# Order of the z projection and its Silu against the mixer's output projection and the last convolution tap, on TensorE and ScalarE

A Trainium2 kernel in raw Bass, reviewed for correctness before it was run.

## The reference

~~~python
import numpy as np
import jax
import jax.numpy as jnp
def _softmax(x, axis=-1):
    return jax.nn.softmax(x, axis=axis)
def _gelu(x):
    return jax.nn.gelu(x, approximate=True)
def _silu(x):
    return jax.nn.silu(x)
def _sigmoid(x):
    return jax.nn.sigmoid(x)
def _layernorm(x, axis=-1, eps=1e-05):
    m = jnp.mean(x, axis=axis, keepdims=True)
    v = jnp.var(x, axis=axis, keepdims=True)
    return (x - m) / jnp.sqrt(v + eps)
def _scatter_add(tgt, idx, src, axis=0):
    return tgt.at[idx].add(src)
def _segment_sum(src, seg, n):
    return jax.ops.segment_sum(src, seg, n)
kernel_name = 'mk_adaln_d1_jaxref_r4_ac8eb7'
def setup_inputs(seed: int=0):
    np.random.seed(seed)
    _w = jnp.asarray
    def _L0_attn_setup():
        import jax, jax.numpy as jnp
        import numpy as np
        DIM = 256
        STATE = 64
        HEADS = 8
        EXPAND = 2
        INNER = DIM * EXPAND
        HEAD_DIM = INNER // HEADS
        KERNEL = 4
        B, L = (2, 512)
        EPS = 1e-05
        def _causal_conv(x, conv_w, conv_b):
            x_pad = jnp.pad(x, ((0, 0), (KERNEL - 1, 0), (0, 0)))
            w = conv_w[:, 0, :]
            y = sum((x_pad[:, k:k + x.shape[1], :] * w[:, k] for k in range(KERNEL)))
            return y + conv_b
        def _ssd_scan(x, b, c, dt, a):
            state0 = jnp.zeros((x.shape[0], HEADS, STATE, HEAD_DIM), x.dtype)
            def step(state, inp):
                x_t, b_t, c_t, dt_t = inp
                decay = jnp.exp(dt_t * a)[..., None, None]
                b_bar = dt_t[..., None] * b_t
                state = decay * state + b_bar[..., None] * x_t[:, :, None, :]
                y_t = jnp.einsum('bhn,bhnp->bhp', c_t, state)
                return (state, y_t)
            xs = (x.transpose(1, 0, 2, 3), b.transpose(1, 0, 2, 3), c.transpose(1, 0, 2, 3), dt.transpose(1, 0, 2))
            _, ys = jax.lax.scan(step, state0, xs)
            return ys.transpose(1, 0, 2, 3)
        key = jax.random.key(seed)
        ks = jax.random.split(key, 12)
        s = 0.02
        return {'input_tensor': jax.random.normal(ks[0], (B, L, DIM), jnp.float32), 'Wx': jax.random.normal(ks[1], (INNER, DIM), jnp.float32) * s, 'Wz': jax.random.normal(ks[2], (INNER, DIM), jnp.float32) * s, 'conv_w': jax.random.normal(ks[3], (INNER, 1, KERNEL), jnp.float32) * s, 'conv_b': jnp.zeros((INNER,), jnp.float32), 'Wb': jax.random.normal(ks[4], (HEADS * STATE, INNER), jnp.float32) * s, 'Wc': jax.random.normal(ks[5], (HEADS * STATE, INNER), jnp.float32) * s, 'Wdt': jax.random.normal(ks[6], (HEADS, INNER), jnp.float32) * s, 'b_dt': jnp.zeros((HEADS,), jnp.float32), 'log_a': jnp.log(jnp.full((HEADS,), 0.5, jnp.float32)), 'd_param': jnp.ones((HEADS,), jnp.float32), 'gn_w': jnp.ones((INNER,), jnp.float32), 'gn_b': jnp.zeros((INNER,), jnp.float32), 'Wout': jax.random.normal(ks[7], (DIM, INNER), jnp.float32) * s}
    _L0_attn_in = _L0_attn_setup()
    def _L0_ffn_setup():
        import jax, jax.numpy as jnp
        import numpy as np
        B, S, D, H, F = (4, 1024, 256, 16, 1024)
        CAP = 0.125
        ROPE_BASE = 10000.0
        def rmsnorm(x, g):
            return x * jax.lax.rsqrt(jnp.mean(x * x, -1, keepdims=True) + 1e-06) * g
        def rope(t, pos):
            hd = t.shape[-1]
            inv = 1.0 / ROPE_BASE ** (jnp.arange(0, hd, 2, dtype=jnp.float32) / hd)
            f = pos[:, None, :, None].astype(jnp.float32) * inv
            emb = jnp.concatenate([f, f], axis=-1)
            cos, sin = (jnp.cos(emb), jnp.sin(emb))
            rot = jnp.concatenate([-t[..., hd // 2:], t[..., :hd // 2]], axis=-1)
            return t * cos + rot * sin
        key = jax.random.key(seed)
        ks = jax.random.split(key, 9)
        scale = 0.02
        x = jax.random.normal(ks[0], (B, S, D), jnp.float32)
        causal = jnp.where(jnp.tril(jnp.ones((S, S), bool)), 0.0, -1000000000.0).astype(jnp.float32)
        attention_mask = jnp.broadcast_to(causal[None, None], (B, 1, S, S))
        position_ids = jnp.broadcast_to(jnp.arange(S, dtype=jnp.int32), (B, S))
        return {'x': x, 'attention_mask': attention_mask, 'position_ids': position_ids, 'router_w': jax.random.normal(ks[1], (D, 1), jnp.float32) * scale, 'router_b': jnp.zeros((1,), jnp.float32), 'wq': jax.random.normal(ks[2], (D, D), jnp.float32) * scale, 'wk': jax.random.normal(ks[3], (D, D), jnp.float32) * scale, 'wv': jax.random.normal(ks[4], (D, D), jnp.float32) * scale, 'wo': jax.random.normal(ks[5], (D, D), jnp.float32) * scale, 'w1': jax.random.normal(ks[6], (D, F), jnp.float32) * scale, 'w2': jax.random.normal(ks[7], (F, D), jnp.float32) * scale, 'ln1': jnp.ones((D,), jnp.float32), 'ln2': jnp.ones((D,), jnp.float32)}
    _L0_ffn_in = _L0_ffn_setup()
    _L0_c = _w((lambda *s: np.random.randn(*s).astype(np.float32) * 0.05)(8, 256))
    _L0_wmod = _w((lambda *s: np.random.randn(*s).astype(np.float32) * 0.05)(256, 6 * 256) * 256 ** (-0.5))
    _d = {'L0_attn_input_tensor': _L0_attn_in['input_tensor'], 'L0_attn_Wx': _L0_attn_in['Wx'], 'L0_attn_Wz': _L0_attn_in['Wz'], 'L0_attn_conv_w': _L0_attn_in['conv_w'], 'L0_attn_conv_b': _L0_attn_in['conv_b'], 'L0_attn_Wb': _L0_attn_in['Wb'], 'L0_attn_Wc': _L0_attn_in['Wc'], 'L0_attn_Wdt': _L0_attn_in['Wdt'], 'L0_attn_b_dt': _L0_attn_in['b_dt'], 'L0_attn_log_a': _L0_attn_in['log_a'], 'L0_attn_d_param': _L0_attn_in['d_param'], 'L0_attn_gn_w': _L0_attn_in['gn_w'], 'L0_attn_gn_b': _L0_attn_in['gn_b'], 'L0_attn_Wout': _L0_attn_in['Wout'], 'L0_ffn_attention_mask': _L0_ffn_in['attention_mask'], 'L0_ffn_position_ids': _L0_ffn_in['position_ids'], 'L0_ffn_router_w': _L0_ffn_in['router_w'], 'L0_ffn_router_b': _L0_ffn_in['router_b'], 'L0_ffn_wq': _L0_ffn_in['wq'], 'L0_ffn_wk': _L0_ffn_in['wk'], 'L0_ffn_wv': _L0_ffn_in['wv'], 'L0_ffn_wo': _L0_ffn_in['wo'], 'L0_ffn_w1': _L0_ffn_in['w1'], 'L0_ffn_w2': _L0_ffn_in['w2'], 'L0_ffn_ln1': _L0_ffn_in['ln1'], 'L0_ffn_ln2': _L0_ffn_in['ln2'], 'L0_c': _L0_c, 'L0_wmod': _L0_wmod}
    _x0 = _d['L0_attn_input_tensor']
    _d['L0_attn_input_tensor'] = jax.random.normal(jax.random.fold_in(jax.random.key(seed), 1), (8, 1024, 256), dtype=_x0.dtype)
    del _x0
    return _d
def reference(L0_attn_input_tensor, L0_attn_Wx, L0_attn_Wz, L0_attn_conv_w, L0_attn_conv_b, L0_attn_Wb, L0_attn_Wc, L0_attn_Wdt, L0_attn_b_dt, L0_attn_log_a, L0_attn_d_param, L0_attn_gn_w, L0_attn_gn_b, L0_attn_Wout, L0_ffn_attention_mask, L0_ffn_position_ids, L0_ffn_router_w, L0_ffn_router_b, L0_ffn_wq, L0_ffn_wk, L0_ffn_wv, L0_ffn_wo, L0_ffn_w1, L0_ffn_w2, L0_ffn_ln1, L0_ffn_ln2, L0_c, L0_wmod):
    def _L0_attn_ref(input_tensor, Wx, Wz, conv_w, conv_b, Wb, Wc, Wdt, b_dt, log_a, d_param, gn_w, gn_b, Wout):
        import jax, jax.numpy as jnp
        import numpy as np
        DIM = 256
        STATE = 64
        HEADS = 8
        EXPAND = 2
        INNER = DIM * EXPAND
        HEAD_DIM = INNER // HEADS
        KERNEL = 4
        B, L = (2, 512)
        EPS = 1e-05
        def _causal_conv(x, conv_w, conv_b):
            x_pad = jnp.pad(x, ((0, 0), (KERNEL - 1, 0), (0, 0)))
            w = conv_w[:, 0, :]
            y = sum((x_pad[:, k:k + x.shape[1], :] * w[:, k] for k in range(KERNEL)))
            return y + conv_b
        def _ssd_scan(x, b, c, dt, a):
            state0 = jnp.zeros((x.shape[0], HEADS, STATE, HEAD_DIM), x.dtype)
            def step(state, inp):
                x_t, b_t, c_t, dt_t = inp
                decay = jnp.exp(dt_t * a)[..., None, None]
                b_bar = dt_t[..., None] * b_t
                state = decay * state + b_bar[..., None] * x_t[:, :, None, :]
                y_t = jnp.einsum('bhn,bhnp->bhp', c_t, state)
                return (state, y_t)
            xs = (x.transpose(1, 0, 2, 3), b.transpose(1, 0, 2, 3), c.transpose(1, 0, 2, 3), dt.transpose(1, 0, 2))
            _, ys = jax.lax.scan(step, state0, xs)
            return ys.transpose(1, 0, 2, 3)
        bsz, seq, _ = input_tensor.shape
        x = input_tensor @ Wx.T
        z = input_tensor @ Wz.T
        x = _causal_conv(x, conv_w, conv_b)
        x = jax.nn.silu(x)
        b = (x @ Wb.T).reshape(bsz, seq, HEADS, STATE)
        c = (x @ Wc.T).reshape(bsz, seq, HEADS, STATE)
        dt = jax.nn.softplus(x @ Wdt.T + b_dt)
        xh = x.reshape(bsz, seq, HEADS, HEAD_DIM)
        a = -jnp.exp(log_a)
        y = _ssd_scan(xh, b, c, dt, a)
        y = y + d_param[None, None, :, None] * xh
        yg = y
        mean = yg.mean(axis=(1, 3), keepdims=True)
        var = yg.var(axis=(1, 3), keepdims=True)
        yn = (yg - mean) / jnp.sqrt(var + EPS)
        yn = yn * gn_w.reshape(1, 1, HEADS, HEAD_DIM) + gn_b.reshape(1, 1, HEADS, HEAD_DIM)
        yn = yn.reshape(bsz, seq, INNER)
        out = yn * jax.nn.silu(z)
        return out @ Wout.T
    def _L0_ffn_ref(x, attention_mask, position_ids, router_w, router_b, wq, wk, wv, wo, w1, w2, ln1, ln2):
        import jax, jax.numpy as jnp
        import numpy as np
        B, S, D, H, F = (4, 1024, 256, 16, 1024)
        CAP = 0.125
        ROPE_BASE = 10000.0
        def rmsnorm(x, g):
            return x * jax.lax.rsqrt(jnp.mean(x * x, -1, keepdims=True) + 1e-06) * g
        def rope(t, pos):
            hd = t.shape[-1]
            inv = 1.0 / ROPE_BASE ** (jnp.arange(0, hd, 2, dtype=jnp.float32) / hd)
            f = pos[:, None, :, None].astype(jnp.float32) * inv
            emb = jnp.concatenate([f, f], axis=-1)
            cos, sin = (jnp.cos(emb), jnp.sin(emb))
            rot = jnp.concatenate([-t[..., hd // 2:], t[..., :hd // 2]], axis=-1)
            return t * cos + rot * sin
        b, s, d = x.shape
        hd = d // H
        weights = (x @ router_w)[..., 0] + router_b[0]
        k = int(CAP * s)
        topv, topi = jax.lax.top_k(weights, k)
        thr = topv[:, -1]
        sel_mask = (weights > thr[:, None]).astype(x.dtype)
        kc = k - 1
        sel_idx = jnp.sort(topi[:, :kc], axis=1)
        bidx = jnp.arange(b)[:, None]
        x_sel = x[bidx, sel_idx]
        pos_sel = position_ids[bidx, sel_idx]
        w_sel = weights[bidx, sel_idx]
        m = attention_mask[:, 0]
        m_sel = m[bidx[:, :, None], sel_idx[:, :, None], sel_idx[:, None, :]]
        hn = rmsnorm(x_sel, ln1)
        def heads(t):
            return t.reshape(b, kc, H, hd).transpose(0, 2, 1, 3)
        q = rope(heads(hn @ wq), pos_sel)
        kk = rope(heads(hn @ wk), pos_sel)
        v = heads(hn @ wv)
        sc = jnp.einsum('bhqd,bhkd->bhqk', q, kk) / np.sqrt(hd).astype(np.float32)
        sc = sc + m_sel[:, None]
        a = jax.nn.softmax(sc, axis=-1)
        o = jnp.einsum('bhqk,bhkd->bhqd', a, v).transpose(0, 2, 1, 3).reshape(b, kc, d) @ wo
        x1 = x_sel + o
        x2 = x1 + jax.nn.gelu(rmsnorm(x1, ln2) @ w1) @ w2
        proc = x2 * w_sel[..., None]
        out = jnp.zeros_like(x).at[bidx, sel_idx].set(proc)
        return out + x * (1.0 - sel_mask)[..., None]
    x = L0_attn_input_tensor
    mod = (_silu(L0_c) @ L0_wmod).reshape(L0_c.shape[0], 6, 1, -1)
    sa, ca, ga, sb, cb, gb = (mod[:, 0], mod[:, 1], mod[:, 2], mod[:, 3], mod[:, 4], mod[:, 5])
    ga = (2 * (ga >= 0) - 1) * jnp.maximum(jnp.abs(ga), 0.25)
    gb = (2 * (gb >= 0) - 1) * jnp.maximum(jnp.abs(gb), 0.25)
    h = _layernorm(x, axis=-1) * (1 + ca) + sa
    x = x + ga * _L0_attn_ref(h, L0_attn_Wx, L0_attn_Wz, L0_attn_conv_w, L0_attn_conv_b, L0_attn_Wb, L0_attn_Wc, L0_attn_Wdt, L0_attn_b_dt, L0_attn_log_a, L0_attn_d_param, L0_attn_gn_w, L0_attn_gn_b, L0_attn_Wout)
    h = _layernorm(x, axis=-1) * (1 + cb) + sb
    x = x + gb * _L0_ffn_ref(h, L0_ffn_attention_mask, L0_ffn_position_ids, L0_ffn_router_w, L0_ffn_router_b, L0_ffn_wq, L0_ffn_wk, L0_ffn_wv, L0_ffn_wo, L0_ffn_w1, L0_ffn_w2, L0_ffn_ln1, L0_ffn_ln2)
    return x
_drawn_inputs = setup_inputs
def setup_inputs(seed=0):
    import zlib
    import numpy as np
    out = dict(_drawn_inputs(seed))
    spreads = {'L0_attn_conv_b': (0.0, 0.308),
     'L0_attn_b_dt': (0.0, 0.8),
     'L0_attn_log_a': (-0.6931471824645996, 0.6),
     'L0_attn_d_param': (1.0, 0.6),
     'L0_attn_gn_w': (1.0, 0.6),
     'L0_attn_gn_b': (0.0, 0.8),
     'L0_ffn_ln1': (1.0, 0.6),
     'L0_ffn_ln2': (1.0, 0.6)}
    factors = {'L0_attn_Wx': 8.0,
     'L0_attn_Wz': 2.741,
     'L0_attn_conv_w': 8.0,
     'L0_attn_Wb': 8.0,
     'L0_attn_Wc': 8.0,
     'L0_attn_Wdt': 8.0,
     'L0_attn_Wout': 2.705,
     'L0_ffn_wq': 8.0,
     'L0_ffn_wk': 8.0,
     'L0_ffn_wv': 8.0,
     'L0_ffn_wo': 8.0,
     'L0_ffn_w1': 8.0,
     'L0_ffn_w2': 8.0}
    for name, (base, spread) in spreads.items():
        noise = np.random.default_rng([zlib.crc32(name.encode()), seed]).standard_normal(out[name].shape)
        drawn = base * np.exp(spread * noise) if base else spread * noise
        out[name] = jnp.asarray(drawn.astype(out[name].dtype))
    for name, factor in factors.items():
        out[name] = (out[name] * factor).astype(out[name].dtype)
    return out
~~~

## The kernel before

This version passed the check below.

Parts that the change does not touch are left out, as marked.

~~~python
from contextlib import ExitStack
import concourse.bass as bass
from concourse import mybir
from concourse.alu_op_type import AluOpType as ALU
F32 = mybir.dt.float32
BF16 = mybir.dt.bfloat16
I32 = mybir.dt.int32
U32 = mybir.dt.uint32
ACT = mybir.ActivationFunctionType
AX = mybir.AxisListType
P = 128
NB, L, D = 8, 1024, 256
MB = 4
INNER, HEADS, STATE, TAPS = 512, 8, 64, 4
T = L // P
KD, KC = D // P, INNER // P
HALF = L // 2
NG = 4
ROWS = 3 * NG
FH, HD, F = 16, 16, 1024
KSEL = L // 8
NSEL = KSEL - 1
FT = F // P
EPS = 1e-5
MASKED = -1e30
ROPE_BASE = 10000.0
PI = 3.141592653589793
ROUND = 12582912.0
TWO_PI = (6.28125, 0.0019352436065673828, 6.35732715934e-08)
SD_MOD, SD_MIX, SD_ALL = 11, 13, 17
SP_ALL = 48
DT_FLOOR = 2.0 ** -60
CHAINS = {"A": 4, "V": 9, "D": 7, "S": 3, "G": 20, "R": 45}
PER_BATCH = {}
# ... lines 35 to 61 left out
def adaln_block(nc, x, wxT, wzT, wbT, wcT, wdtT, woT, cols, bdt, loga, mask, pos, rw, rb,
                wqkv, wo, w1, w2, lncols, cT, wmod, out):
    ctx = ExitStack()
    with ctx:
        def sb(name, shape, dt=F32):
            return ctx.enter_context(nc.sbuf_tensor(name, shape, dt))
# ... lines 68 to 72 left out
        def sig(name, per=1):
            sem = ctx.enter_context(nc.semaphore(name))
            PER_BATCH[id(sem)] = per
            return sem
        mod_d = nc.dram_tensor("mod_scratch", (NB, 6 * D), F32, kind="Internal").ap()
        x1_d = nc.dram_tensor("x1_scratch", (L, D), F32, kind="Internal").ap()
# ... lines 79 to 120 left out
        BT = sb("BT", [P, 2, KC, HALF])
        CT = sb("CT", [P, 2, KC, HALF])
        EC = sb("EC", [P, KC * L])
# ... lines 124 to 134 left out
        XB = sb("XB", [P, 2, 2, INNER])
# ... lines 136 to 190 left out
        AT = EC[:, 2048:4096].rearrange("p (h n) -> p h n", h=FH)
# ... lines 192 to 216 left out
        ps = [ctx.enter_context(nc.psum_tensor(f"ps{i}", [P, 512], F32)) for i in range(8)]
        wload = ctx.enter_context(nc.semaphore("first_weights_loaded"))
        wload2 = ctx.enter_context(nc.semaphore("mixer_weights_loaded"))
        fload = ctx.enter_context(nc.semaphore("ffn_weights_loaded"))
        mload = ctx.enter_context(nc.semaphore("mod_head_loaded"))
        cload = ctx.enter_context(nc.semaphore("condition_loaded"))
        aload = ctx.enter_context(nc.semaphore("log_a_loaded"))
        xhead = ctx.enter_context(nc.semaphore("x_head_loaded"))
        wxload = ctx.enter_context(nc.semaphore("wx_loaded"))
        mload2 = ctx.enter_context(nc.semaphore("mod_rest_loaded"))
        setup_pool = ctx.enter_context(nc.semaphore("setup_pool"))
        setup_dve = ctx.enter_context(nc.semaphore("setup_dve"))
        setup_act = ctx.enter_context(nc.semaphore("setup_act"))
        setup_pe = ctx.enter_context(nc.semaphore("setup_pe"))
        mod_stored = ctx.enter_context(nc.semaphore("mod_stored"))
# ... lines 232 to 315 left out
        J_Z, J_DT, J_UT, J_CUM, J_L, J_R, J_EC = 12, 28, 30, 32, 37, 38, 41
        J_H = ((0, 1), (3, 5))
        J_X = ((4, 2, 6, 7), (8, 9, 10, 11))
        J_Z_LAST = J_EC + 8
        def z_job(b, half, m):
            return (J_Z_LAST if b == NB - 1 else J_Z) + half * KC + m
        J_BC = ((20, 21, 22, 23, 24, 25, 26, 27), (29, 31, 33, 34, 35, 36, 39, 40))
# ... lines 323 to 392 left out
        def _(pool):
# ... lines 394 to 473 left out
            def scaled(b, c):
                pool.wait_ge(xt_filled, at(xt_filled, b, c + 1))
                s = xT[:, :, c * P:(c + 1) * P]
                g.tensor_tensor(s, s, cols_s[:, :, 5:6].broadcast_to([P, KC, P]), ALU.mult).then_inc(scaled_ready, 1)
            def decays(b, last):
                scaled(b, 0)
                scaled(b, 1)
                for c in range(1, T - 1):
# ... lines 482 to 487 left out
                    if c in (1, 2):
                        carry_columns(b, 1, (2 * c - 2, 2 * c - 1))
                    if c == 4 and not last:
                        ln_in(b + 1, 0)
                if not last:
                    ln_in(b + 1, 1)
                pool.wait_ge(modrow_loaded, at(modrow_loaded, b, 16))
# ... lines 495 to 535 left out
            def ffn_first(b):
# ... lines 537 to 539 left out
                small_pow(b, fs2_ready, frr2_ready, 4)
            def rest(b, f, last=False):
                carry(b, 0)
                carry_columns(b, 0, range(KC))
                if f is not None:
                    scatter(f)
                decays(b, last)
                out_(b)
            rest(0, None)
            for b in range(1, NB):
                ffn_first(b - 1)
                rest(b, b - 1, last=b == NB - 1)
            ffn_first(NB - 1)
            scatter(NB - 1)
        @block.scalar
        def _(act):
# ... lines 556 to 588 left out
            def x_copies(b, tiles):
                for half, ms in tiles:
                    for m in ms:
# ... lines 592 to 596 left out
                        ins.then_inc(proj.drained[q % 4], 1)
            def last_tap(b, half):
                if later(b):
                    act.wait_ge(out_filled, at(out_filled, b - 1, 2 * half + 2))
# ... lines 601 to 612 left out
                    q = z_job(b, half, m)
                    act.wait_ge(*proj.full(b, q))
                    a.activation(zs[:, m, half * HALF:(half + 1) * HALF], proj.bank(q)[:, :], ACT.Silu
                                 ).then_inc(proj.drained[q % 4], 1)
            def softplus(b):
                a.preload_act_table_set("natural_log_exp_and_others")
                act.wait_ge(u_ready, at(u_ready, b, 1))
                a.activation(ue, ue, ACT.Exp, scale=-1.0).then_inc(l_ready, 1)
                act.wait_ge(l_ready, at(l_ready, b, 1))
                a.activation(ul, ue, ACT.Ln, bias=1.0).then_inc(l_ready, 1)
            def log_dt(b):
                act.wait_ge(da_ready, at(da_ready, b, 2))
                a.activation(lnd, lnd, ACT.Ln).then_inc(lnd_ready, 1)
            def bc_copies(b, half, ms):
                for m in ms:
                    q = J_BC[half][m]
                    act.wait_ge(*proj.full(b, q))
                    a.activation((BT if m < KC else CT)[:, half, m % KC, :], proj.bank(q)[:, :], ACT.Copy
                                 ).then_inc(proj.drained[q % 4], 1)
            def w_exp(b):
                act.wait_ge(dif_ready, at(dif_ready, b, 1))
                a.activation(wx_, dif, ACT.Exp).then_inc(wexp_ready, 1)
            def right_rows(b):
                act.wait_ge(*proj.full(b, J_R))
                bank = proj.bank(J_R)[:, :].bitcast(BF16)
                for k in range(NG):
                    ins = a.activation(R8[:, k, :], bank, ACT.Copy, scale=headsel[:, k:k + 1])
                ins.then_inc(proj.drained[J_R % 4], 1)
            def ec(b, half):
                for k in range(KC):
                    q = J_EC + half * KC + k
                    act.wait_ge(*proj.full(b, q))
                    a.activation(ECv[:, k, half * HALF:(half + 1) * HALF], proj.bank(q)[:, :], ACT.Exp
                                 ).then_inc(proj.drained[q % 4], 1)
            def scan(b, last):
                def decay(c):
                    for s in range(2):
                        act.wait_ge(cd_filled, at(cd_filled, b, 2 * c + s + 1))
                        if c or later(b):
                            act.wait_ge(Mt_ready, at(Mt_ready, b, 2 * (c - 1) + s + 1 if c else 0))
                        a.activation(Eg[:, s * HALF:(s + 1) * HALF], ps[s][:, :], ACT.Exp
                                     ).then_inc(Eg_ready, 1)
                def tokens(c):
                    if c == 0 and later(b):
                        act.wait_ge(so_ready, at(so_ready, b - 1, 1))
                    act.wait_ge(xt_filled, at(xt_filled, b, c + 1))
                    if c >= 2:
                        act.wait_ge(y_filled, at(y_filled, b, c - 1))
                        act.wait_ge(s_filled, at(s_filled, b, c - 1))
                    a.activation(XB[:, c % 2, 0, :], ps[6][:, :], ACT.Copy).then_inc(Xd_ready, 1)
                decay(0)
                tokens(0)
                for c in range(1, T):
                    if c == T - 1 and not last:
                        ln_apply(b + 1, 0)
                    tokens(c)
                    decay(c)
                if not last:
                    ln_rows(b + 1, 0)
                    ln_apply(b + 1, 1)
            def ffn_wrow(b):
                for j in range(2):
                    act.wait_ge(*ffn.full(b, F_WROW + j))
                    bank = ffn.bank(F_WROW + j)
                    ins = a.activation(wrow[:, j * HALF:(j + 1) * HALF], bank[:, :], ACT.Copy)
                    ins.then_inc(ffn.drained[(F_WROW + j) % 4], 1)
            def ffn_hnT(b):
                act.wait_ge(*ffn.full(b, F_HNT))
                bank = ffn.bank(F_HNT)
                ins = a.activation(hnT_, bank[:, 0:D], ACT.Copy)
                ins.then_inc(ffn.drained[F_HNT % 4], 1)
            def ffn_v(b):
                act.wait_ge(*ffn.full(b, F_V))
                bank = ffn.bank(F_V)
                act.wait_ge(vz_ready, at(vz_ready, b, 1))
                for e in range(2):
                    ins = a.activation(vz[:, e::2, e * HD:(e + 1) * HD],
                                       bank[:, 0:D].rearrange("p (i e n) -> p i e n", e=2, n=HD)[:, :, e, :], ACT.Copy)
                ins.then_inc(ffn.drained[F_V % 4], 1)
            def ffn_sin(b):
                act.wait_ge(ang_ready, at(ang_ready, b, 1))
                a.activation(sc_[:, :, :], ang[:, :, :], ACT.Sin).then_inc(sin_ready, 1)
            def ffn_qT(b):
                for j, dst in ((F_QT, qT), (F_KT, kT)):
                    act.wait_ge(*ffn.full(b, j))
                    bank = ffn.bank(j)
                    ins = a.activation(dst.rearrange("p m n -> p (m n)"), bank[:, :], ACT.Copy)
                    ins.then_inc(ffn.drained[j % 4], 1)
            def ffn_softmax(b):
                for h in range(FH):
                    if h % 4 == 0:
                        act.wait_ge(mx_ready, at(mx_ready, b, h // 4 + 1))
                    a.activation(scr[:, h, 0:NSEL], scr[:, h, 0:NSEL], ACT.Exp, bias=mx[:, h:h + 1],
                                 accum_out=den[:, h:h + 1]).then_inc(prob_ready, 1)
            def ffn_AT(b):
                for j in range(4):
                    act.wait_ge(*ffn.full(b, F_AT + j))
                    bank = ffn.bank(F_AT + j)
                    ins = a.activation(AT[0:NSEL, 4 * j:4 * j + 4, :].rearrange("p t n -> p (t n)"),
                                       bank[0:NSEL, :], ACT.Copy)
                    ins.then_inc(ffn.drained[(F_AT + j) % 4], 1)
            def ffn_oT(b):
                act.wait_ge(*ffn.full(b, F_AV))
                a.activation(oT_, ffn.bank(F_AV)[:, 0:D], ACT.Copy).then_inc(ffn.drained[F_AV % 4], 1)
            def ffn_hnbT(b):
                act.wait_ge(*ffn.full(b, F_HNBT))
                bank = ffn.bank(F_HNBT)
                ins = a.activation(hnT_, bank[:, 0:D], ACT.Copy)
                ins.then_inc(ffn.drained[F_HNBT % 4], 1)
            def ffn_gelu(b):
                for j in range(2):
                    act.wait_ge(*ffn.full(b, F_W1 + j))
                    bank = ffn.bank(F_W1 + j)
                    ins = a.activation(gT[:, 4 * j:4 * j + 4, :].rearrange("p t n -> p (t n)"), bank[:, :],
                                       ACT.Gelu_apprx_tanh)
                    ins.then_inc(ffn.drained[(F_W1 + j) % 4], 1)
            def batch(b, f, last=False):
                x_copies(b, ((0, (0, 1)),))
                ln_rows(b, 1)
                x_copies(b, ((0, (2, 3)),))
                if f is None:
                    mod_rest()
                x_copies(b, ((1, (0,)),))
                if f is not None:
                    gn_apply(f)
                x_copies(b, ((1, (1, 2, 3)),))
                if f is None:
                    act.wait_ge(wload, 16 * len(first_loads))
                    act.wait_ge(aload, 16)
                    a.activation(arow[:, :], arow[:, :], ACT.Exp).then_inc(setup_act, 1)
                last_tap(b, 0)
                if not last:
                    z_silu(b, 0, 0)
                if not last:
                    z_silu(b, 0, 1)
                last_tap(b, 1)
                if not last:
                    z_silu(b, 1, 0)
                x_silu(b, 0, 0)
                if f is not None:
                    ffn_wrow(f)
                if not last:
                    z_silu(b, 1, 1)
                x_silu(b, 0, 1)
                if f is not None:
                    second_norm(f)
                if f is None:
                    act.wait_ge(mod_stored, 16)
                    act.wait_ge(setup_pool, SP_ALL)
                bc_copies(b, 0, (0, 1, 2, 3, 4))
                x_silu(b, 1, 0)
                bc_copies(b, 0, (5, 6))
                x_silu(b, 1, 1)
                bc_copies(b, 0, (7,))
                if f is not None:
                    ffn_hnT(f)
                    ffn_sin(f)
                bc_copies(b, 1, (0,))
                softplus(b)
                if f is not None:
                    ffn_v(f)
                bc_copies(b, 1, (1,))
                log_dt(b)
                if f is not None:
                    ffn_qT(f)
                bc_copies(b, 1, (2,))
                if f is not None:
                    ffn_softmax(f)
                bc_copies(b, 1, (3, 4))
                if f is not None:
                    ffn_AT(f)
                w_exp(b)
                bc_copies(b, 1, (5,))
                if f is not None:
                    ffn_oT(f)
                right_rows(b)
                bc_copies(b, 1, (6, 7))
                if f is not None:
                    ffn_hnbT(f)
                ec(b, 0)
                if f is not None:
                    ffn_gelu(f)
                ec(b, 1)
                scan(b, last)
            ln_apply(0, 0)
            ln_rows(0, 0)
            ln_apply(0, 1)
            batch(0, None)
            for b in range(1, NB - 1):
                batch(b, b - 1)
            batch(NB - 1, NB - 2, last=True)
            f = NB - 1
            z_silu(f, 0, 0)
            z_silu(f, 0, 1)
            z_silu(f, 1, 0)
            gn_apply(f, (0,))
            z_silu(f, 1, 1)
            gn_apply(f, (1,))
            ffn_wrow(f)
            second_norm(f)
            ffn_hnT(f)
            ffn_sin(f)
            ffn_v(f)
            ffn_qT(f)
            ffn_softmax(f)
            ffn_AT(f)
            ffn_oT(f)
            ffn_hnbT(f)
            ffn_gelu(f)
        @block.vector
        def _(dve):
            v = nc.vector
            n = [0]
            def link(ins):
                ins.then_inc(setup_dve, 1)
                n[0] += 1
                dve.wait_ge(setup_dve, n[0])
            def take_waits():
                v.tensor_copy(spare[:, 1:2], mhalf[:, 0:1])
            def ln_stats(b, tiles):
                if not later(b):
                    dve.wait_ge(xhead, 16)
                if later(b) or tiles[0] >= 4:
                    dve.wait_ge(x_loaded, at(x_loaded, b, 16))
                for t in tiles:
                    ins = v.bn_stats(st6[:, t, :], xin[:, t, :])
                    if t % 4 == 3:
                        chA(dve, b, ins)
            def mod_column(b):
                if later(b):
                    dve.wait_ge(*proj.read(b - 1, J_H[1][1]))
                v.tensor_copy(mc[:, :], mcol[:, :, bass.ds(b, 1)].rearrange("p a n -> p (a n)")
                              ).then_inc(mc_ready, 1)
            def ln_var(b, half):
                q = slice(4 * half, 4 * half + 4)
                take_waits()
                for t in range(4 * half, 4 * half + 4):
                    ins = v.bn_aggr(mv[:, t, :], st6[:, t, :])
                chA(dve, b, ins)
                v.tensor_scalar(rstd[:, q], mv[:, q, 1], EPS, None, ALU.add).then_inc(var_ready, 1)
            dve.wait_ge(setup_pool, 4)
            ln_stats(0, range(4))
            ln_var(0, 0)
            ln_stats(0, range(4, T))
            ln_var(0, 1)
            chA.end()
            dve.wait_ge(setup_pe, 1)
            link(v.tensor_copy(mcol[:, 0:2, :], ps[7][:, 0:2 * NB].rearrange("p (a n) -> p a n", a=2)))
            link(v.tensor_scalar(mcol[:, 2:4, :], ps[7][:, 2 * NB:4 * NB].rearrange("p (a n) -> p a n", a=2),
                                 1.0, None, ALU.add))
            mod_column(0)
            dve.wait_ge(setup_act, 3)
            link(v.tensor_scalar(mod8[:, 4 * D:5 * D], mod8[:, 4 * D:5 * D], 1.0, None, ALU.add))
            dve.wait_ge(setup_pool, SP_ALL)
            for i in (2, 5):
                s = mod8[:, i * D:(i + 1) * D]
                link(v.tensor_scalar(sgn8, s, 0.0, 2.0, ALU.is_ge, ALU.mult))
                link(v.scalar_tensor_tensor(abs8, s, -1.0, s, ALU.mult, ALU.max))
                link(v.tensor_scalar(abs8, abs8, 0.25, None, ALU.max))
                link(v.scalar_tensor_tensor(s, sgn8, -1.0, abs8, ALU.add, ALU.mult))
            assert n[0] == SD_MOD, n[0]
            dve.wait_ge(setup_act, 4)
            link(v.tensor_scalar(arow[:, :], arow[:, :], -1.0, None, ALU.mult))
            link(v.tensor_reduce(headsel[:, :], hsum, AX.X, ALU.add))
            assert n[0] == SD_MIX
            def fold_ln():
# ... lines 879 to 942 left out
            def state_weights(b):
# ... lines 944 to 946 left out
                chD.end()
            def scan(b, last):
                def weigh(c):
                    if c == T - 1:
# ... lines 951 to 996 left out
                for c in range(T):
                    if c + 1 < T:
                        weigh(c + 1)
                        masked(c + 1)
                    if c == 3 and not last:
                        mod_column(b + 1)
                        ln_stats(b + 1, (0, 1))
                    if c == 4 and not last:
                        ln_stats(b + 1, (2, 3))
                        ln_var(b + 1, 0)
                    if c == 5 and not last:
                        ln_stats(b + 1, (4, 5, 6, 7))
                        ln_var(b + 1, 1)
# ... lines 1010 to 1226 left out
            def ffn_end(b):
# ... lines 1228 to 1237 left out
                chR.end()
            def batch(b, f, last=False):
                if f is not None:
                    out_(f)
# ... lines 1242 to 1270 left out
                else:
                    fold_ln()
                scan(b, last)
            batch(0, None)
            for b in range(1, NB - 1):
                batch(b, b - 1)
            batch(NB - 1, NB - 2, last=True)
            f = NB - 1
            out_(f)
# ... lines 1280 to 1293 left out
        def _(pe):
# ... lines 1295 to 1341 left out
            def x_proj(b, half, ms):
                pe.wait_ge(*proj.read(b, J_H[half][1]))
                for m in ms:
                    project(b, J_X[half][m], wx_s, m, hT, KD, half)
            def z_proj(b, half, ms):
                for m in ms:
                    project(b, z_job(b, half, m), wz_s, m, hT, KD, half)
# ... lines 1349 to 1400 left out
            def intra(b, c):
# ... lines 1402 to 1410 left out
                ins.then_inc(y_filled, 1)
            def scan(b, last):
                def turn(c):
                    if c or later(b):
# ... lines 1415 to 1476 left out
                for c in range(T - 1):
# ... lines 1478 to 1480 left out
                    inter(b, c)
                    if c == T - 2 and not last:
                        ln_in(b + 1, 0)
                    intra(b, c)
# ... lines 1485 to 1521 left out
                    pe.wait_ge(*ffn.read(b, F_IDX - 4))
                bank = ffn.bank(F_IDX)
                pe.wait_ge(P_ready, at(P_ready, b, T))
                for t in range(T):
                    ins = t_.matmul(bank[:, 0:2], Pmb[:, t, :], tok[:, t, :], start=t == 0, stop=t == T - 1)
                ins.then_inc(ffn.filled[F_IDX % 4], 1)
            def ffn_turn(b, q, src):
                if q >= 4:
                    pe.wait_ge(*ffn.read(b, q - 4))
                bank = ffn.bank(q)
                for k in range(KD):
                    ins = t_.transpose(bank[:, k * P:(k + 1) * P], src[:, k * P:(k + 1) * P], ident[:, :])
                ins.then_inc(ffn.filled[q % 4], 1)
            def ffn_mask(b):
                pe.wait_ge(mclamp_ready, at(mclamp_ready, b, 1))
                for j in range(2):
                    if F_MT + j >= 4:
                        pe.wait_ge(*ffn.read(b, F_MT + j - 4))
                    bank = ffn.bank(F_MT + j)
                    for i in range(4):
                        t = 4 * j + i
                        ins = t_.transpose(bank[:, i * P:(i + 1) * P], mrows[:, t * P:(t + 1) * P], ident[:, :])
                    ins.then_inc(ffn.filled[(F_MT + j) % 4], 1)
            def ffn_msel(b):
                if F_MSEL >= 4:
                    pe.wait_ge(*ffn.read(b, F_MSEL - 4))
                bank = ffn.bank(F_MSEL)
                pe.wait_ge(*ffn.read(b, F_MT + 1))
                for t in range(T):
                    ins = t_.matmul(bank[:, 0:P], mT[:, t, :], Pm[:, t, :], start=t == 0, stop=t == T - 1)
                ins.then_inc(ffn.filled[F_MSEL % 4], 1)
            def ffn_qkv(b):
                pe.wait_ge(*ffn.read(b, F_HNT))
                for q, o, w in ((F_QK, 0, 2 * D), (F_V, 2 * D, D)):
                    if q >= 4:
                        pe.wait_ge(*ffn.read(b, q - 4))
                    bank = ffn.bank(q)
                    for k in range(KD):
                        ins = t_.matmul(bank[:, 0:w], hnT[:, k, :], wqkv_s[:, k, o:o + w],
                                        start=k == 0, stop=k == KD - 1)
                    ins.then_inc(ffn.filled[q % 4], 1)
            def ffn_qT(b):
                pe.wait_ge(rope_ready, at(rope_ready, b, 1))
                for s in range(2):
                    if F_QT + s >= 4:
                        pe.wait_ge(*ffn.read(b, F_QT + s - 4))
                    bank = ffn.bank(F_QT + s)
                    for m in range(4):
                        ins = t_.transpose(bank[:, m * P:(m + 1) * P],
                                           qkr[:, s, 4 * m:4 * m + 4, :].rearrange("p h n -> p (h n)"), ident[:, :])
                    ins.then_inc(ffn.filled[(F_QT + s) % 4], 1)
            def ffn_scores(b):
                pe.wait_ge(*ffn.read(b, F_KT))
                for r in range(4):
                    pe.wait_ge(*ffn.read(b, F_SC + r - 4))
                for m in range(4):
                    for r in range(4):
                        q = slice(32 * r, 32 * r + 32)
                        ins = t_.matmul(ffn.bank(F_SC + r)[:, m * P:m * P + NSEL], qT[q, m, :], kT[q, m, 0:NSEL],
                                        start=True, stop=True)
                        if m == 3:
                            ins.then_inc(ffn.filled[(F_SC + r) % 4], 1)
            def ffn_AT(b):
                for r in range(4):
                    if F_AT + r >= 4:
                        pe.wait_ge(*ffn.read(b, F_AT + r - 4))
                    bank = ffn.bank(F_AT + r)
                    pe.wait_ge(pn_ready, at(pn_ready, b, r + 1))
                    for m in range(4):
                        ins = t_.transpose(bank[0:NSEL, m * P:(m + 1) * P], scr[:, 4 * r + m, 0:NSEL], ident[:, :])
                    ins.then_inc(ffn.filled[(F_AT + r) % 4], 1)
            def ffn_av(b):
                pe.wait_ge(*ffn.read(b, F_AV - 4))
                bank = ffn.bank(F_AV)
                pe.wait_ge(*ffn.read(b, F_V))
                for r in range(4):
                    pe.wait_ge(*ffn.read(b, F_AT + r))
                for k in range(KD):
                    for e in range(2):
                        for i in range(4):
                            h = 8 * k + 2 * i + e
                            ins = t_.matmul(bank[32 * i:32 * i + 32, k * P:(k + 1) * P], vz[0:NSEL, h, :],
                                            AT[0:NSEL, 4 * (h % 4) + h // 4, :], start=e == 0, stop=e == 1)
                ins.then_inc(ffn.filled[F_AV % 4], 1)
            def ffn_wo(b):
                if F_WO >= 4:
                    pe.wait_ge(*ffn.read(b, F_WO - 4))
                bank = ffn.bank(F_WO)
                pe.wait_ge(*ffn.read(b, F_AV))
                for k in range(KD):
                    ins = t_.matmul(bank[:, 0:D], oT[:, k, :], fwo_s[:, k, :], start=k == 0, stop=k == KD - 1)
                ins.then_inc(ffn.filled[F_WO % 4], 1)
            def ffn_w1(b):
                pe.wait_ge(*ffn.read(b, F_HNBT))
                for j in range(2):
                    if F_W1 + j >= 4:
                        pe.wait_ge(*ffn.read(b, F_W1 + j - 4))
                    bank = ffn.bank(F_W1 + j)
                    for i in range(4):
                        f = 4 * j + i
                        for k in range(KD):
                            ins = t_.matmul(bank[:, i * P:(i + 1) * P], w1_s[:, k, f * P:(f + 1) * P], hnT[:, k, :],
                                            start=k == 0, stop=k == KD - 1)
                    ins.then_inc(ffn.filled[(F_W1 + j) % 4], 1)
            def ffn_w2(b):
                if F_W2 >= 4:
                    pe.wait_ge(*ffn.read(b, F_W2 - 4))
                bank = ffn.bank(F_W2)
                pe.wait_ge(*ffn.read(b, F_W1 + 1))
                for f in range(FT):
                    ins = t_.matmul(bank[:, 0:D], gT[:, f, :], w2_s[:, f, :], start=f == 0, stop=f == FT - 1)
                ins.then_inc(ffn.filled[F_W2 % 4], 1)
            def batch(b, f):
                if f is None:
                    pe.wait_ge(wxload, 16)
                x_proj(b, 0, (0,))
                if f is not None:
                    inter(f, T - 1)
                    intra(f, T - 1)
                x_proj(b, 0, (1,))
                ln_in(b, 1)
                x_proj(b, 0, (2,))
                if f is not None:
                    gn_stats(f)
                x_proj(b, 0, (3,))
                if f is None:
                    mod_rest()
                x_proj(b, 1, range(4))
                if f is None:
                    pe.wait_ge(wload, 16 * len(first_loads))
                if f is not None:
                    out_(f)
                if b < NB - 1:
                    z_proj(b, 0, range(4))
                    z_proj(b, 1, range(2))
                if f is not None:
                    ffn_wrow(f)
                if b < NB - 1:
                    z_proj(b, 1, (2, 3))
                if f is None:
                    pe.wait_ge(wload2, 16 * len(mixer_loads))
                    pe.wait_ge(setup_dve, SD_MIX)
                    pe.wait_ge(setup_pool, SP_ALL)
                    pe.wait_ge(setup_act, 4)
                bc_proj(b, 0, (0, 1, 2))
                if f is not None:
                    ffn_rank(f)
                bc_proj(b, 0, (3,))
                if f is not None:
                    ffn_idx(f)
                bc_proj(b, 0, (4, 5, 6, 7))
                dt_proj(b)
                if f is not None:
                    pe.wait_ge(hn_ready, at(hn_ready, f, 1))
                    ffn_turn(f, F_HNT, hn)
                    ffn_mask(f)
                bc_proj(b, 1, (0,))
                dt_cols(b)
                if f is not None:
                    ffn_qkv(f)
                    ffn_msel(f)
                bc_proj(b, 1, (1,))
                decay_sums(b)
                if f is not None:
                    ffn_qT(f)
                bc_proj(b, 1, (2,))
                if f is not None:
                    ffn_scores(f)
                bc_proj(b, 1, (3, 4))
                if f is not None:
                    ffn_AT(f)
                bc_proj(b, 1, (5,))
                if f is not None:
                    ffn_av(f)
                decay_rows(b)
                if f is not None:
                    ffn_wo(f)
                bc_proj(b, 1, (6,))
                bc_proj(b, 1, (7,))
                if f is not None:
                    pe.wait_ge(hnb_ready, at(hnb_ready, f, 1))
                    ffn_turn(f, F_HNBT, hn)
                carry_rows(b, 0)
                if f is not None:
                    ffn_w1(f)
                carry_rows(b, 1)
                if f is not None:
                    ffn_w2(f)
                scan(b, b == NB - 1)
            pe.wait_ge(setup_pool, 9)
            keep_busy(8, ps[3])
            mod_columns()
            keep_busy(6, ps[3])
            ln_in(0, 0)
            keep_busy(3, ps[3])
            batch(0, None)
            pe.wait_ge(fload, 16 * len(ffn_loads))
            pe.wait_ge(setup_dve, SD_ALL)
            for b in range(1, NB):
                batch(b, b - 1)
            f = NB - 1
            inter(f, T - 1)
            intra(f, T - 1)
            pe.wait_ge(Eg_ready, at(Eg_ready, f, 2 * T))
            pe.wait_ge(Mt_ready, at(Mt_ready, f, 2 * T))
            z_proj(f, 0, range(3))
            gn_stats(f)
            z_proj(f, 0, (3,))
            z_proj(f, 1, range(4))
            out_(f)
            keep_busy(12)
            ffn_wrow(f)
            keep_busy(36)
            ffn_rank(f)
            keep_busy(6)
            ffn_idx(f)
            keep_busy(30)
            pe.wait_ge(hn_ready, at(hn_ready, f, 1))
            ffn_turn(f, F_HNT, hn)
            ffn_mask(f)
            ffn_qkv(f)
            ffn_msel(f)
            ffn_qT(f)
            keep_busy(8)
            ffn_scores(f)
            keep_busy(24)
            ffn_AT(f)
            ffn_av(f)
            ffn_wo(f)
            keep_busy(6)
            pe.wait_ge(hnb_ready, at(hnb_ready, f, 1))
            ffn_turn(f, F_HNBT, hn)
            ffn_w1(f)
            ffn_w2(f)
def kernel(**inputs):
    import concourse.bacc as bacc
    import numpy as np
    from concourse.bass_utils import run_bass_kernel_spmd
    def arr(name):
        return np.asarray(inputs[name])
    def by_partition(w):
        return np.ascontiguousarray(w.reshape(-1, P, w.shape[-1]).transpose(1, 0, 2))
    rep = INNER // HEADS
    heads = [2 * k + (r + k) % 2 for k in range(KC) for r in range(2)]
    states = np.concatenate([np.arange(h * STATE, (h + 1) * STATE) for h in heads])
    columns = np.concatenate([
        arr("L0_attn_conv_w")[:, 0, :], arr("L0_attn_conv_b")[:, None],
        np.repeat(arr("L0_attn_d_param"), rep)[:, None], arr("L0_attn_gn_w")[:, None],
        arr("L0_attn_gn_b")[:, None]], axis=1)
    lncols = np.stack([arr("L0_ffn_ln1").reshape(KD, P).T, arr("L0_ffn_ln2").reshape(KD, P).T], axis=1)
    arrays = {
        "x": arr("L0_attn_input_tensor"),
        "wxT": arr("L0_attn_Wx").T, "wzT": arr("L0_attn_Wz").T, "wbT": arr("L0_attn_Wb")[states].T,
        "wcT": arr("L0_attn_Wc")[states].T,
        "wdtT": np.pad(arr("L0_attn_Wdt")[heads].T, ((0, 0), (0, 32 - HEADS))),
        "woT": arr("L0_attn_Wout").T, "cols": by_partition(columns),
        "bdt": np.tile(np.pad(arr("L0_attn_b_dt")[heads], (0, 32 - HEADS)), 4)[:, None],
        "loga": arr("L0_attn_log_a")[heads],
        "mask": arr("L0_ffn_attention_mask").reshape(MB * L, L),
        "pos": arr("L0_ffn_position_ids").reshape(MB * L, 1),
        "rw": arr("L0_ffn_router_w").reshape(D), "rb": arr("L0_ffn_router_b"),
        "wqkv": np.concatenate([arr("L0_ffn_wq"), arr("L0_ffn_wk"), arr("L0_ffn_wv")], axis=1),
        "wo": arr("L0_ffn_wo"), "w1": arr("L0_ffn_w1"), "w2": arr("L0_ffn_w2"), "lncols": lncols,
        "cT": arr("L0_c").T, "wmod": arr("L0_wmod"),
# ... lines 1786 to 1788 left out
    for name, a in arrays.items():
        arrays[name] = a = np.ascontiguousarray(a)
        aps[name] = nc.dram_tensor(name, a.shape, mybir.dt.from_np(a.dtype), kind="ExternalInput").ap()
    out = nc.dram_tensor("out", (NB * L, D), F32, kind="ExternalOutput").ap()
# ... lines 1793 to 1796 left out
~~~

## The change

The change fills TensorE's wait for the previous batch's group norm and gate. It issues the four first-half z projections of the new batch before the previous batch's `out_(f)`. ScalarE follows the same order: it drains those four projections through `z_silu(b, 0, 0)` and `z_silu(b, 0, 1)`, then runs both `last_tap` calls, which need the output projection. The job numbers, banks and semaphores stay as they were.

~~~diff
--- before.py
+++ after.py
@@ -739,13 +739,12 @@
                 if f is None:
                     act.wait_ge(wload, 16 * len(first_loads))
                     act.wait_ge(aload, 16)
                     a.activation(arow[:, :], arow[:, :], ACT.Exp).then_inc(setup_act, 1)
-                last_tap(b, 0)
                 if not last:
                     z_silu(b, 0, 0)
-                if not last:
                     z_silu(b, 0, 1)
+                last_tap(b, 0)
                 last_tap(b, 1)
                 if not last:
                     z_silu(b, 1, 0)
                 x_silu(b, 0, 0)
@@ -1648,12 +1647,13 @@
                     mod_rest()
                 x_proj(b, 1, range(4))
                 if f is None:
                     pe.wait_ge(wload, 16 * len(first_loads))
+                if b < NB - 1:
+                    z_proj(b, 0, range(4))
                 if f is not None:
                     out_(f)
                 if b < NB - 1:
-                    z_proj(b, 0, range(4))
                     z_proj(b, 1, range(2))
                 if f is not None:
                     ffn_wrow(f)
                 if b < NB - 1:
~~~

## The check

The check is the build for the chip, then a run in the instruction-level simulator with its race detector on. The run must end, and the outputs must be finite and agree with the reference within bounds. The ways it can end:

A. it passes
B. a data race: two accesses to the same memory (SBUF, PSUM or DRAM) that nothing orders, a PSUM bank conflict among them
C. a semaphore race: a wait that different increments can meet, or an increment or clear that is not ordered with a wait and can change what the wait sees
D. deadlock or hang: instructions wait on each other for ever, whether the build finds the cycle, the simulator stops, or the run times out
E. NaN or inf turns up in an output or on the way
F. wrong values: finite, but they differ from the reference by more than the check allows
G. a read of memory that was never written or still holds another tile's data, or an access out of bounds
H. the build refuses the kernel: no space, an operand or instruction that the hardware rules do not allow, or a check of the builder such as low-precision accumulation
I. the chip stops the program with an error

## The review, before the run

**1. `zs`, the gate buffer (most doubtful).**
- `z_silu` writes `zs[:, m, half * HALF:(half + 1) * HALF]`. The index has no batch parity, so batch b overwrites batch f = b-1 in place.
- The reader for f is the product of the normalised y with silu(z), which must finish before `out_(f)` can multiply by `wo`.
- That product cannot be a ScalarE instruction. An ACTIVATE computes `func(scale * in + bias)`, with scale and bias as immediates or one value per partition (the Trainium skill, "ScalarE: Activation LUTs"). `gn_apply(f)` can therefore apply the affine, but the product with `zs` belongs to VectorE or GpSimd. ScalarE's program order does not cover it.

Before the change, two edges put the first-half overwrite after that read:
- On TensorE, `out_(f)` preceded `z_proj(b, 0, range(4))`. `act.wait_ge(*proj.full(b, q))` for jobs 12 to 15 therefore implied that the gate of f was done.
- On ScalarE, `last_tap(b, 0)` came first, with `act.wait_ge(out_filled, at(out_filled, b - 1, 2 * half + 2))`. That is two fills of `out_(f)` for half 0.

The change removes both edges for half 0. Job 12 now needs only job 8 drained, and `x_copies(b, ((1, (0,)),))` does that even before `gn_apply(f)`. Jobs 13 to 15 need jobs 9 to 11, drained by the three copies just after `gn_apply(f)`. Nothing in that path waits for the gate. ScalarE can finish `gn_apply(f)`, make three copies and write `zs[:, 0, 0:512]` while another engine may still be reading it.

An explicit wait at the head of `z_silu` would close this. The visible body waits on `proj.full` alone. Twelve hidden lines hold the rest of `last_tap`, all of `x_silu`, and the `def` and `for` of `z_silu`. That leaves little room for a guarded wait, and the old order made one unnecessary. The diff adds none. Batch 0 has no earlier reader, so the first exposure is b = 1.

**2. `zs`, second half.** `z_proj(b, 1, range(2))` still follows `out_(f)`, and `z_silu(b, 1, 0)` still follows `last_tap(b, 1)`, which waits for four fills. Safe.

**3. xT and the last tap.** Both `last_tap` calls keep their own `out_filled` waits of 2 and 4. Running them later only weakens the hazard. Safe.

**4. proj banks and counts.** Jobs 12 to 15 use banks 0 to 3. Each bank still sees 8, 12, 16, 20 in that order on both engines, with one `drained` increment per job. The values behind `proj.full` and `proj.read` do not move.

**5. Output banks.** `out_` is hidden. In the old code z projections followed it directly and waited only on proj's own reads, which suggests separate banks. The last-batch tail already runs `z_proj` before `out_(f)`.

**6. Deadlock.**
- TensorE: z jobs 12 to 15 wait for x copies, which wait for `gn_apply(f)`. That follows `gn_stats(f)`, issued earlier on TensorE.
- `out_(f)` then needs the gate.
- Jobs 16 and 17 need `z_silu(b, 0, 0)`, which no longer sits behind `last_tap(b, 0)`.
- ScalarE's `last_tap(b, 0)` needs `out_(f)`, which follows jobs that ScalarE has already enabled. No cycle was found.

**7. Weights and first trip.** `pe.wait_ge(wload, 16 * len(first_loads))` still precedes the moved z projection when f is None. In batch 0, TensorE's order is unchanged. hT half 0 is complete, since `x_proj(b, 0, ...)` already reads it.

**8. Last batch.** Both moved pieces are skipped: `b < NB - 1` on TensorE, `not last` on ScalarE. The `J_Z_LAST` path is untouched.

**9. Numerics, shapes, dtypes.** No operand changes. A wrong value could come only from the early overwrite of `zs`, and the race detector should report that first.

The place that deserves the least trust is `z_silu(b, 0, 0)` standing ahead of `last_tap(b, 0)` while `z_proj(b, 0, range(4))` also stands ahead of `out_(f)`.

Chances: A 0.30, B 0.62, C 0.01, D 0.03, E 0.005, F 0.02, G 0.005, H 0.005, I 0.005.

Forecast: B

## The result

The version failed with a data race.

~~~text
RaceCondition: Single-core race (core 0)
WRITE(zs) without proper synchronization with prior op READ(zs) which is DVE instruction #178, but this WRITE is only synchronized with DVE instructions through #177.
Prior Instruction I-3921 : DVE TensorTensor wait:S[yn_ready]>=1 out=[dt.float32@xT_set:[[4096, 128], [1, 512]]] in=[dt.float32@xT_set:[[4096, 128], [1, 512]], dt.float32@zs_set:[[4096, 128], [1, 512]]] op=AluOpType.mult  update:S[gated_ready]++1
Current Instruction I-1460 : ACT Activation wait:S[proj_filled0]>=17 out=[dt.float32@zs_set:[[4096, 128], [1, 512]]] in=[dt.float32@ps0_set:[[512, 128], [1, 512]], 0, 1, 0] func=ActivationFunctionType.Silu  update:S[proj_drained0]++1
~~~

## The repair

A later version passed the same check. Against the failing version:

~~~diff
--- before.py
+++ after.py
@@ -606,18 +606,20 @@
             def x_silu(b, half, pair):
                 for m in (2 * pair, 2 * pair + 1):
                     s = xT[:, m, half * HALF:(half + 1) * HALF]
                     act.wait_ge(conv_ready, at(conv_ready, b, half * KC + m + 1))
                     a.activation(s, s, ACT.Silu).then_inc(xT_ready, 1)
             def z_silu(b, half, pair):
                 for m in (2 * pair, 2 * pair + 1):
                     q = z_job(b, half, m)
                     act.wait_ge(*proj.full(b, q))
+                    if later(b) and b < NB - 1:
+                        act.wait_ge(gd_ready, at(gd_ready, b - 1, half * KC + m + 1))
                     a.activation(zs[:, m, half * HALF:(half + 1) * HALF], proj.bank(q)[:, :], ACT.Silu
                                  ).then_inc(proj.drained[q % 4], 1)
             def softplus(b):
                 a.preload_act_table_set("natural_log_exp_and_others")
                 act.wait_ge(u_ready, at(u_ready, b, 1))
                 a.activation(ue, ue, ACT.Exp, scale=-1.0).then_inc(l_ready, 1)
                 act.wait_ge(l_ready, at(l_ready, b, 1))
                 a.activation(ul, ue, ACT.Ln, bias=1.0).then_inc(l_ready, 1)
             def log_dt(b):
~~~

## Why

**The two accesses**
- `zs` has no batch index. `z_silu` writes `zs[:, m, half * HALF:(half + 1) * HALF]`, so each batch overwrites the gate of the batch before.
- The tool names the reader: DVE TensorTensor I-3921. It multiplies a 512-column piece of `xT` by a 512-column piece of `zs`, after `wait:S[yn_ready]>=1`, and increments `gated_ready`.
- The writer is ACT Activation I-1460, a Silu from `ps0` into `zs`. Its printed wait is `S[proj_filled0]>=17`.

**Which trip writes**
- The proj jobs of an ordinary batch run from 0 to `J_EC + 7` = 48. `J_Z_LAST` is 49 and is used only in the last batch.
- Jobs 0, 4, ..., 48 fall on bank 0, which is 13 fills per batch if each job increments once.
- In the next batch, jobs 0, 4, 8 and 12 then give 14, 15, 16 and 17. Fill 17 is job 12 of b = 1, which is `z_job(1, 0, 0)`, written by `z_silu(1, 0, 0)` with m = 0.
- The helper that computes the wait value is left out. The agreement with the printed 17 supports the count.
- The reader's `yn_ready>=1` fits the first gate product of batch 0.

**Why nothing orders them**

The old code had two edges, and the change removed both for half 0.
- On TensorE, `out_(f)` stood before `z_proj(b, 0, range(4))`. A full bank for job 12 meant that `out_(f)`, which consumes the gated values, had already run. That `out_` waits for the gate is inferred, because its body is left out.
- On ScalarE, `last_tap(b, 0)` stood before `z_silu(b, 0, 0)`. For half 0 it waits for `out_filled` at 2 fills of batch b - 1.

On that inference, either edge alone would still have covered half 0: a full bank implies it through TensorE, and the `out_filled` wait implies it on ScalarE. With both gone, ScalarE runs `gn_apply(0)`, three x copies and then the Silu. `gn_apply` presumably produces `yn_ready`, which DVE waits for. Before that Silu, ScalarE waits for nothing that DVE signals after the multiply. The tool says the write is ordered only through DVE #177 and the read is #178, one instruction short.

**The repair**

The cure is `act.wait_ge(gd_ready, at(gd_ready, b - 1, half * KC + m + 1))`. For b = 1, half 0, m = 0 it waits for the first gate product of batch 0. Each later slice waits for the product with its own number, 1 to 8 in half-major order. That `gd_ready` is the semaphore printed as `gated_ready` is inferred from the names and the index.

On that reading this is a real order. The Silu cannot start until the multiply that reads the old slice has completed and signalled. It also keeps the earlier z projection.

The condition `later(b) and b < NB - 1` adds no order of its own. Batch 0 has no earlier reader. The last batch runs `z_silu(f, ...)` after its whole `batch` call, whose `last_tap` waits already cover the gate of batch NB - 2. For half 1 the wait adds little, since `z_proj(b, 1, range(2))` still follows `out_(f)` and `last_tap(b, 1)` still precedes that Silu.

The wait introduces no cycle in the visible order: ScalarE issues `gn_apply(f)` before it reaches `z_silu(b, 0, 0)`. The later version passed.

**Not settled**
- Which instruction is DVE #177, and through which semaphore ScalarE learned of it.
- Whether the stale overwrite ever happened in time. The checker reports the missing order, not a wrong value.
- Restoring only one of the two old orders was not run.

## On a chip

A chip could be harmed: the engines run their own instruction streams and are ordered only by semaphores (the Trainium skill, "Trainium Architecture — The Big Picture"), so ScalarE may replace silu(z) of batch b - 1 before VectorE multiplies by it, giving finite wrong values and no error. How often it would is not shown: no run on a chip is printed, and ScalarE still has three copies to make after `gn_apply(f)`. That the order is missing rests on the tool's message and the visible code.

## The review in hindsight

The review was right on letter, buffer, half, first trip and the pair of lines.

Two observations decided it. The first was that `zs` carries no batch parity. The second was that the product with `zs` cannot be an ACTIVATE, so "ScalarE's program order does not cover it". It then listed both old edges and showed that each was removed for half 0, where reviewing either moved line alone would have left one edge standing. It placed the first exposure at b = 1, and the count of 17 on `proj_filled0` leads to the same trip.

It could not exclude a wait in the hidden head of `z_silu`. It said so and gave B 0.62. The repair's context lines show that head, and it had no such wait.

There are two small slips, with no effect on the forecast. Item 4 says "Each bank still sees 8, 12, 16, 20 in that order". Those four jobs are bank 0's only; bank 1 sees 9, 13, 17 and 21, and so on. The conclusion that the order and counts do not change still holds. Item 6 says that jobs 12 to 15 wait for x copies that wait for `gn_apply(f)`. Job 12 needs only the copy of job 8, which stands before `gn_apply(f)`, as item 1 says.

## What to carry to other kernels

When a change moves a producer earlier, list every edge that used to keep it behind each reader of its buffer's old data, including orders that come free from another engine's program order or from a neighbouring wait. Here two such edges each covered the reuse of a single-copy buffer, and one change removed both for its first half. If none is left for some reader, add a wait on a semaphore that this reader increments on completion, for the slice that is about to be overwritten, and check that the wait closes no cycle.
